# A change to a kernel

A Trainium2 kernel in raw Bass. Each change is traced through the code before it is run; then its result is given, and at the end why.

## The inputs

From the reference program:

~~~python
kernel_name = 'mk_perceiver_d2_seqx_r4_59e694'
~~~

The reference program's inputs, by name, type and shape:

~~~text
x: float32 [1, 128, 256]
ctx_1024: float32 [1, 12544, 256]
mask_Bx1xSxS2_ik1: int32 [1, 1, 128, 12544]
L0_xattn_Wq: float32 [256, 256]
L0_xattn_bq: float32 [256]
L0_xattn_Wk: float32 [256, 256]
L0_xattn_bk: float32 [256]
L0_xattn_Wv: float32 [256, 256]
L0_xattn_bv: float32 [256]
L0_xattn_Wo: float32 [256, 256]
L0_xattn_bo: float32 [256]
L0_attn_wq: float32 [256, 256]
L0_attn_wk: float32 [256, 256]
L0_attn_wv: float32 [256, 256]
L0_attn_wgq: float32 [256, 128]
L0_attn_wgk: float32 [256, 128]
L0_attn_wgv: float32 [256, 128]
L0_attn_r_out_w: float32 [128, 256]
L0_attn_gate_local_w: float32 [16, 16]
L0_attn_gate_remote_w: float32 [16, 16]
L0_attn_w_out: float32 [256, 256]
L0_ffn_W_gate: float32 [256, 8]
L0_ffn_W_in: float32 [8, 256, 1024]
L0_ffn_b_in: float32 [8, 1024]
L0_ffn_W_out: float32 [8, 1024, 256]
L0_ffn_b_out: float32 [8, 256]
L1_xattn_ln_g: float32 [256]
L1_xattn_ln_b: float32 [256]
L1_xattn_Wq: float32 [256, 1024]
L1_xattn_Wkv: float32 [256, 2048]
L1_xattn_Wm: float32 [256, 1024]
L1_xattn_Wo: float32 [1024, 256]
L1_xattn_bo: float32 [256]
L1_attn_Wq: float32 [256, 256]
L1_attn_Wk: float32 [256, 256]
L1_attn_Wv: float32 [256, 256]
L1_attn_Wo: float32 [256, 256]
L1_ffn_Wr: float32 [256, 16]
L1_ffn_br: float32 [16]
L1_ffn_W1: float32 [16, 256, 1024]
L1_ffn_b1: float32 [16, 1024]
L1_ffn_W2: float32 [16, 1024, 256]
L1_ffn_b2: float32 [16, 256]
~~~

## The kernel

This version passes the check below. Parts that the changes do not touch are left out, as marked.

~~~python
import numpy as np
import concourse.bass as bass
from concourse import mybir
from concourse.alu_op_type import AluOpType as ALU
from contextlib import ExitStack
ACT = mybir.ActivationFunctionType
AX = mybir.AxisListType
FP32 = mybir.dt.float32
FP16 = mybir.dt.float16
INT32 = mybir.dt.int32
P = 128
D = 256
DC = D // P
KEYS = 12544
TILES = 7
BLK = TILES * P
NBLK = KEYS // BLK
HEADS = 16
SPLIT = 4
WSCALE = 16.0
MASKED = -1.0e12
HUGE = 3.0e38
HID = 1024
HT = HID // P
SLOTS = 2
class Cross:
    def __init__(self, name, head_dim, feature_cols, masked, sem):
        self.name = name
        self.dv = head_dim
        self.cols = feature_cols
        self.masked = masked
        self.together = 64 // head_dim if head_dim < 64 else 2
        self.width = P // self.together
        self.used = HEADS // self.together * P
        self.heads_per_turn = max(32 // head_dim, 1)
        self.slots = 2 * self.together
        self.before = self.context_groups() + [("natural", 0, t) for t in range(TILES)] \
            + [("keys", x) for x in self.keys_at(-1)]
        self.first, self.body, self.final = ([g for h in range(HEADS) for g in self.period(h, kind)]
                                             for kind in ("first", "body", "final"))
        self.epilogue = [g for h in range(HEADS, HEADS + 4) for g in self.period(h, "final")]
        self.banks = {g: j % 3 for j, g in enumerate(self.body)}
        for k in (0, 1):
            for r in range(2):
                self.banks["probs", HEADS - 2 + k, r] = self.banks["probs", k - 2, r]
        self.banks["factors", 1] = self.banks["factors", -1]
        self.ctx_in = sem(name + "_ctx_in")
        self.ring_full = [sem(f"{name}_ring_full{i}") for i in range(3)]
        self.ring_free = [sem(f"{name}_ring_free{i}") for i in range(3)]
        self.high = sem(name + "_high")
        self.scores = sem(name + "_scores")
        self.blkmax = sem(name + "_blkmax")
        self.negmax = sem(name + "_negmax")
        self.probs = sem(name + "_probs")
        self.shift = sem(name + "_shift")
        self.corr = sem(name + "_corr")
        self.sums = sem(name + "_sums")
        self.pv = sem(name + "_pv")
        self.scaled = sem(name + "_scaled")
        self.acc = sem(name + "_acc")
    def context_groups(self):
        return [("context", c, r) for c in range(DC) for r in range(2)]
    def keys_at(self, h):
        ahead = {7: (h + 1, h + 2), 6: ()}.get(h % 8, (h + 2,))
        return [k % HEADS // self.heads_per_turn for k in ahead if k % self.heads_per_turn == 0]
    def natural_at(self, h):
        tiles = {2: (0,), 3: (1, 2), 4: (3,), 5: (4, 5), 6: (6,)}
        return (1 if h < HEADS // 2 else 0), tiles.get(h % (HEADS // 2), ())
    def context_at(self, h):
        return {7: self.context_groups()[0:2], 8: self.context_groups()[2:3], 9: self.context_groups()[3:4]}.get(h, [])
    def period(self, h, kind):
        last = kind == "final"
        keys = [("keys", x) for x in self.keys_at(h)] if h < HEADS - last else []
        turned = [("probs", h - 2, r) for r in range(2)] if h - 2 < HEADS and not (kind == "first" and h < 2) else []
        half, tiles = self.natural_at(h)
        nat = [("natural", half, t) for t in tiles] if h < (HEADS // 2 if last else HEADS) else []
        if h % 8 != 2:
            return keys + nat[0:1] + turned[0:1] + nat[1:2] + turned[1:2] + ([] if last else self.context_at(h))
        factors = [("factors", h // 8 - 1)] if not (kind == "first" and h == 2) else []
        return keys + turned + factors + nat
    def count(self, b, group, what):
        done = lambda groups: sum(1 for g in groups if what(g))
        upto = lambda groups: done(groups[:groups.index(group) + 1])
        if isinstance(b, int) and b == 0:
            return done(self.before) + upto(self.first)
        if isinstance(b, int) and b == NBLK - 1:
            start = done(self.before + self.first) + (NBLK - 2) * done(self.body)
            if group in self.final:
                return start + upto(self.final)
            return start + done(self.final) + upto(self.epilogue)
        return b * done(self.body) + (done(self.before + self.first) - done(self.body) + upto(self.body))
    def at(self, b, group):
        bank = self.banks[group]
        return bank, self.count(b, group, lambda g: self.banks[g] == bank)
    def at_first(self, group):
        bank = self.banks[group]
        return bank, sum(1 for g in self.before[:self.before.index(group) + 1] if self.banks[g] == bank)
    def high_at(self, b, group):
        return self.count(b, group, lambda g: g[0] in ("natural", "probs", "context"))
    def last_in_banks(self, groups):
        return list({self.banks[g]: g for g in groups}.values())
    def weighted_at(self, h):
        late = self.together + 2
        return (h - late) // self.together if (h - late) % self.together == 0 else None
def perceiver(nc, a, out):
    ctx = ExitStack()
    with ctx:
        def sb(name, shape, dt=FP32):
            return ctx.enter_context(nc.sbuf_tensor(name, shape, dt))
        def sem(name):
            return ctx.enter_context(nc.semaphore(name))
# ... lines 112 to 119 left out
        stages = {}
        def place(name):
            phase, _, step = name.partition(".")
            return (step, shared[step].index(phase) + 1) if step in shared else (name, 1)
        def stage(name):
            key = place(name)[0]
            if key not in stages:
                stages[key] = sem("step_" + key.replace(".", "_"))
            return stages[key]
        X = sb("X", [P, D])
# ... lines 130 to 145 left out
        vals = sb("vals", [P, TILES * 2048], FP16)
        probs = sb("probs", [P, 2, 1024])
        probsT = sb("probsT", [P, 8, 2, BLK], FP16)
# ... lines 149 to 157 left out
        O = sb("O", [P, 1024])
# ... lines 159 to 207 left out
        attn = kflat[:, 4224:4224 + D]
        kflat16 = probsT[:, :, :, :].rearrange("p a b c -> p (a b c)")
        qx = kflat16[:, 0:4096]
        qhi = kflat16[:, 4096:5120]
# ... lines 212 to 218 left out
        gv_nat = kflat[0:64, 3584:3712]
        rem = kflat[:, 3712:3840]
        xpool = kflat[:, 3840:3968].rearrange("p (c n) -> p c n", c=DC)
        k_self = kflat[:, 6144:7168].rearrange("p (t n) -> p t n", t=8)
        v_ext = kflat[:, 2048:2048 + HEADS * 17].rearrange("p (h d) -> p h d", h=HEADS)
        sp_z, sp_a, sp_w, sp_u = (kflat[:, 4096 + 512 * i:4096 + 512 * (i + 1)] for i in range(4))
        wT = wide_b.rearrange("p (w c n) -> p w c n", w=4, c=DC)
        ps_s = ctx.enter_context(nc.psum_tensor("ps_s", [P, 4 * 512], FP32))
        ps_ring = ctx.enter_context(nc.psum_tensor("ps_ring", [P, 2 * 512], FP32))
        ps_o = ctx.enter_context(nc.psum_tensor("ps_o", [P, 2 * 512], FP32))
        ps_s16 = ps_s[:, :].bitcast(FP16)
        RING = (ps_ring[:, 0:512], ps_ring[:, 512:1024], ps_o[:, 512:1024])
        L0 = Cross("x0", 16, 512, True, sem)
        L1 = Cross("x1", 64, 1024, False, sem)
        def by_row(L):
            return factors[:, 0:HEADS * L.width].rearrange("p (h w) -> p h w", h=HEADS)
        def natural(L, t, heads, part):
            per = 2 * L.cols
            v = vals[:, t * per:(t + 1) * per].rearrange("p (h part d) -> p h part d", part=2, d=L.dv)
            return v[:, heads, part, :]
        def natural_group(L, half, t, part):
            units = L.cols // L.dv // 2
            return natural(L, t, slice(half * units, (half + 1) * units), part)
        def stationary(L, t, head, parts):
            unit = head // 8 * 16 + 8 + head % 8 if L is L0 else head
            at = t * 2 * L.cols + unit * 2 * L.dv
            return vals[:, at + parts.start * L.dv:at + parts.stop * L.dv]
        mask_in = sem("mask_in")
        mask_converted = sem("mask_converted")
        mask_ready = sem("mask_ready")
        expert_in = [sem(f"expert_in{s}") for s in range(SLOTS)]
        hid_full = sem("hid_full")
        hid_ready = sem("hid_ready")
        y_full = sem("y_full")
        y_added = sem("y_added")
        loads = {k: sem("load_" + k) for k in ("x", "x0", "x0b", "la", "f0", "x1", "x1big", "la1", "f1")}
        stored = sem("stored")
        act_step = sem("act_step")
        dve_step = sem("dve_step")
        pool_step = sem("pool_step")
        def chunked(w):
            return w.rearrange("(c p) n -> p c n", p=P)
        def row(v, n=D):
            return v.rearrange("(a n) -> a n", a=1).broadcast_to([P, n])
        LOADS = {
# ... lines 264 to 297 left out
        def arrived(eng, key):
            eng.wait_ge(loads[key], 16 * len(LOADS[key]))
        def after(eng, name):
            eng.wait_ge(stage(name), place(name)[1])
        def expert_rounds(eng, E, body):
            body(0)
            with eng.Fori(0, E // SLOTS - 1) as i:
                body(i + 1)
        block = ctx.enter_context(nc.Block())
        @block.sync
        def _(sp):
            def load(key):
                for dst, src in LOADS[key]:
                    with nc.allow_non_contiguous_dma(reason="a bias vector of 256 values as columns"):
                        sp.dma_start(dst, src).then_inc(loads[key], 16)
            def load_bias_rows():
                after(sp, "bvcol")
                load("x0b")
            def ctx_load(L, b):
                sp.dma_start(ctx_nat[:, :, :], ctx_blocks[b]).then_inc(L.ctx_in, 16)
            def mask_load(b):
                sp.dma_start(mask_raw[:, :], mask_blocks[b]).then_inc(mask_in, 16)
            def expert_load(w1, w2, e, slot):
                sp.dma_start(win[:, slot, :, :], w1[e].rearrange("(c p) n -> p c n", p=P)).then_inc(expert_in[slot], 16)
                sp.dma_start(wout[:, slot, :, :], w2[e].rearrange("(t p) n -> p t n", p=P)).then_inc(expert_in[slot], 16)
            def ctx_stream(L):
                bank, seq = L.at_first(L.context_groups()[-1])
                sp.wait_ge(L.ring_full[bank], seq)
                ctx_load(L, 1)
                if L.masked:
                    sp.wait_ge(mask_ready, 1)
                    mask_load(1)
                with sp.Fori(0, NBLK - 2) as i:
                    bank, seq = L.at(i, L.context_groups()[-1])
                    sp.wait_ge(L.ring_full[bank], seq)
                    ctx_load(L, i + 2)
                    if L.masked:
# ... lines 335 to 358 left out
            for s in range(SLOTS):
                sp.wait_ge(y_full, 8 - SLOTS + s + 1)
                expert_load(*w1, s, s)
            ctx_stream(L1)
            with sp.Fori(0, 16 // SLOTS - 1) as i:
                for s in range(SLOTS):
# ... lines 365 to 368 left out
            sp.wait_ge(stored, 16)
        @block.gpsimd
        def _(pool):
            count = [0]
            def link(ins):
                count[0] += 1
                ins.then_inc(pool_step, 1)
                pool.wait_ge(pool_step, count[0])
            link(pool.memset(ident[:, :], 0.0))
            pool.affine_select(out=ident[:, :], in_=ident[:, :], compare_op=ALU.not_equal, fill=1.0, base=0,
                               pattern=[[-1, P]], channel_multiplier=1).then_inc(stage("ident"), 1)
            pool.memset(bvcol[:, :], 0.0).then_inc(stage("bvcol"), 1)
            link(pool.memset(ident16[:, :], 0.0))
            pool.affine_select(out=ident16[:, :], in_=ident16[:, :], compare_op=ALU.not_equal, fill=1.0, base=0,
                               pattern=[[-1, P]], channel_multiplier=1).then_inc(stage("ident16"), 1)
            pool.memset(ones16[:, :], 1.0).then_inc(stage("ones16"), 1)
            link(pool.memset(headmask[:, :], 1.0))
            link(pool.affine_select(out=headmask[:, :], in_=headmask[:, :], compare_op=ALU.is_ge, fill=0.0, base=0,
                                    pattern=[[-16, 8]], channel_multiplier=1))
            pool.affine_select(out=headmask[:, :], in_=headmask[:, :], compare_op=ALU.is_ge, fill=0.0, base=15,
                               pattern=[[16, 8]], channel_multiplier=-1).then_inc(stage("headmask"), 1)
            def mask_convert(b):
                pool.wait_ge(mask_in, (b + 1) * 16)
                pool.tensor_tensor(pad[:, 1:2], headmask[:, 0:1], headmask[:, 1:2], ALU.add)
                pool.tensor_scalar(mask_raw[:, :].bitcast(FP32), mask_raw[:, :], 0.0, -MASKED, ALU.is_equal,
                                   ALU.mult).then_inc(mask_converted, 1)
            after(pool, "headmask")
            mask_convert(0)
            link(pool.memset(window[:, :], 0.0))
            link(pool.affine_select(out=window[:, :], in_=window[:, :], compare_op=ALU.is_ge, fill=-HUGE, base=0,
                                    pattern=[[-1, P]], channel_multiplier=1))
            link(pool.affine_select(out=window[:, :], in_=window[:, :], compare_op=ALU.is_ge, fill=-HUGE, base=63,
                                    pattern=[[1, P]], channel_multiplier=-1))
            link(pool.memset(latmask[:, :], 0.0))
            link(pool.affine_select(out=latmask[:, :], in_=latmask[:, :], compare_op=ALU.is_ge, fill=-HUGE, base=0,
                                    pattern=[[-2, 64]], channel_multiplier=1))
            link(pool.memset(causal[:, :], 1.0))
            link(pool.affine_select(out=causal[:, :], in_=causal[:, :], compare_op=ALU.is_ge, fill=0.0, base=0,
                                    pattern=[[1, P]], channel_multiplier=-1))
            for e in range(16):
                if e < 8:
                    link(pool.memset(rev8[:, e:e + 1], float(8 - e)))
                link(pool.memset(rev16[:, e:e + 1], float(16 - e)))
            pool.memset(rev16[:, 0:1], 16.0).then_inc(stage("consts"), 1)
            with pool.Fori(0, NBLK - 1) as i:
                mask_convert(i + 1)
        @block.scalar
        def _(act):
            count = [0]
            def link(ins):
                count[0] += 1
                ins.then_inc(act_step, 1)
                act.wait_ge(act_step, count[0])
            def ln_root(tag):
                after(act, tag + ".var")
                act.activation(sd[:, 0:1], sd[:, 1:2], ACT.Sqrt).then_inc(stage(tag + ".sd"), 1)
            def leading(L, place, dst, n, scale=1.0):
                bank, seq = place
                act.wait_ge(L.ring_full[bank], seq)
                src = RING[bank][:, 0:n]
                if len(dst.shape) == 3:
                    src = src.rearrange("p (h d) -> p h d", d=L.dv)
                act.activation(dst, src, ACT.Copy, scale=scale).then_inc(L.high, 1)
            def context(L, places):
                for (_, c, r), at in places:
                    leading(L, at, ctxT[:, 0, c, r * 512:(BLK if r else 512)], 384 if r else 512)
            def naturals(L, half, tiles, at):
                for t in tiles:
                    leading(L, at(("natural", half, t)), natural_group(L, half, t, 0), L.cols // 2, 1.0 / WSCALE)
            def keys(L, x, place):
                bank, seq = place
                act.wait_ge(L.ring_full[bank], seq)
                act.activation(kT[:, x % 4, :], RING[bank].bitcast(FP16)[:, 0:BLK], ACT.Copy)\
                   .then_inc(L.ring_free[bank], 1)
            def mask_order(b, kind):
                act.wait_ge(mask_converted, b + 1)
                if kind != "first":
                    act.wait_ge(L0.negmax, b * HEADS)
                act.activation(mask_add[:, :].rearrange("q (t p) -> q t p", p=P),
                               mask_raw[:, :].bitcast(FP32).rearrange("q (p t) -> q t p", t=TILES),
                               ACT.Copy).then_inc(mask_ready, 1)
            def exps(L, b, h, kind):
                if 0 <= h < HEADS or (h == -1 and kind != "first"):
                    k = h % HEADS
                    act.wait_ge(L.negmax, b * HEADS + (h + 1))
                    if k % 8 == 0 and kind != "first":
                        act.wait_ge(L.sums, b * 2 + (k // 8 - 1))
                    src = masked_s[:, k % 2, :] if L.masked else ps_s[:, 1024 * (k % 2):1024 * (k % 2) + BLK]
                    act.activation(probs[:, k % 2, 0:BLK], src, ACT.Exp, bias=negcur[:, k:k + 1],
                                   scale=-1.0 if L.masked else 1.0,
                                   accum_out=rowsum[:, k:k + 1]).then_inc(L.probs, 1)
            def period(L, b, h, kind):
                groups = L.period(h, kind)
                if L.masked and h == 0:
                    mask_order(b, kind)
                exps(L, b, h - 1, kind)
                for g in groups:
                    if g[0] == "keys" and g[1] % 2 == 0:
                        keys(L, g[1], L.at(b, g))
                    if g[0] == "probs":
                        _, k, r = g
                        leading(L, L.at(b, g), probsT[:, k % L.slots, 0, r * 512:(BLK if r else 512)],
                                384 if r else 512)
                    if g[0] == "natural":
                        naturals(L, g[1], (g[2],), lambda g: L.at(b, g))
                if h % 8 == 1 and not (kind == "first" and h == 1):
                    q = (h // 8 + 1) % 2
                    act.wait_ge(L.shift, b * 2 + h // 8)
                    act.activation(by_row(L)[:, 8 * q:8 * q + 8, :],
                                   shift[:, 8 * q:8 * q + 8].unsqueeze(2).broadcast_to([P, 8, L.width]),
                                   ACT.Exp).then_inc(L.corr, 1)
                context(L, [(g, L.at(b, g)) for g in groups if g[0] == "context"])
            def cross(L):
                context(L, [(g, L.at_first(g)) for g in L.context_groups()])
                naturals(L, 0, range(TILES), L.at_first)
                keys(L, 0, L.at_first(("keys", 0)))
                for h in range(HEADS):
                    period(L, 0, h, "first")
                with act.Fori(0, NBLK - 2) as i:
                    for h in range(HEADS):
                        period(L, i + 1, h, "body")
                for h in range(HEADS + 4):
                    period(L, NBLK - 1, h, "final")
            def softmax_exps(tag, src):
                after(act, tag + ".shifted")
                act.activation(src, src, ACT.Exp).then_inc(stage(tag + ".exps"), 1)
            def experts(E, func, bias_cols, base):
                def round_of_experts(i):
                    for j in range(SLOTS):
                        for half in range(2):
                            act.wait_ge(hid_full, i * (2 * SLOTS) + ((base + j) * 2 + half + 1))
                            bank = (j % 2) * 2 + half
                            for t in range(4):
                                m = half * 4 + t
                                ins = act.activation(
                                    hT[:, j % 2, m, :], ps_s[:, bank * 512 + t * P:bank * 512 + (t + 1) * P], func,
                                    bias=bias_cols[:, bass.ds(i * (SLOTS * HT) + (j * HT + m), 1)])
                            ins.then_inc(hid_ready, 1)
                expert_rounds(act, E, round_of_experts)
            ln_root("x0")
            cross(L0)
            ln_root("la")
            softmax_exps("la.local", wide_a)
            softmax_exps("la.lat", lat_s)
            after(act, "la.gates")
            act.activation(gates[:, :], gates[:, :], ACT.Exp, scale=-1.0).then_inc(stage("la.gexp"), 1)
            ln_root("f0")
            after(act, "f0.top")
            act.activation(gate[:, 6, 0:8], gate[:, 5, 0:8], ACT.Exp).then_inc(stage("f0.exp"), 1)
            experts(8, ACT.Gelu, bin_cols, 0)
            ln_root("x1")
            ln_root("xm")
            after(act, "x1.qkT")
            act.activation(k_self, ps_s[:, 1024:2048].rearrange("p (t n) -> p t n", t=8),
                           ACT.Copy).then_inc(stage("x1.k_self"), 1)
            after(act, "x1.proj")
            act.activation(v_self[:, :], ps_o[:, :], ACT.Copy).then_inc(stage("x1.v_self"), 1)
            softmax_exps("x1.self", wide_a)
            cross(L1)
            ln_root("l1")
            after(act, "l1.abs")
            act.activation(sp_u, sp_a, ACT.Exp, scale=-1.0).then_inc(stage("l1.u"), 1)
            after(act, "l1.w")
            act.activation(sp_a, sp_w, ACT.Ln).then_inc(stage("l1.ln"), 1)
# ... lines 533 to 537 left out
        def _(dve):
            count = [0]
            def link(ins):
                count[0] += 1
                ins.then_inc(dve_step, 1)
                dve.wait_ge(dve_step, count[0])
            def layernorm(tag, src, dst, eps=1e-5):
                link(dve.bn_stats(stats[:, :], src))
                link(dve.bn_aggr(meanvar[:, :], stats[:, :]))
                dve.tensor_scalar(sd[:, 1:2], meanvar[:, 1:2], eps, None, ALU.add).then_inc(stage(tag + ".var"), 1)
                after(dve, tag + ".sd")
                link(dve.reciprocal(sd[:, 1:2], sd[:, 0:1]))
                dve.tensor_scalar(dst, src, meanvar[:, 0:1], sd[:, 1:2], ALU.subtract,
                                  ALU.mult).then_inc(stage(tag + ".xn"), 1)
            def take(tag, dst, src):
                after(dve, tag)
                dve.tensor_copy(dst, src).then_inc(stage(tag + ".sb"), 1)
            def trailing(L, place, high, dst, lead, n, scale=1.0):
                bank, _ = place
                dve.wait_ge(L.high, high)
                src = RING[bank][:, 0:n]
                if len(dst.shape) == 3:
                    src = src.rearrange("p (h d) -> p h d", d=L.dv)
                dve.scalar_tensor_tensor(out=dst, in0=src, scalar=scale, in1=lead, op0=ALU.mult,
                                         op1=ALU.subtract).then_inc(L.ring_free[bank], 1)
            def context(L, places):
                for (_, c, r), at, high in places:
                    cut = slice(r * 512, BLK if r else 512)
                    trailing(L, at, high, ctxT[:, 1, c, cut], ctxT[:, 0, c, cut], 384 if r else 512)
            def naturals(L, half, tiles, at, high):
                for t in tiles:
                    g = ("natural", half, t)
                    trailing(L, at(g), high(g), natural_group(L, half, t, 1), natural_group(L, half, t, 0),
                             L.cols // 2, 1.0 / WSCALE)
            def keys(L, x, place):
                bank, seq = place
                dve.wait_ge(L.ring_full[bank], seq)
                dve.tensor_copy(kT[:, x % 4, :], RING[bank].bitcast(FP16)[:, 0:BLK]).then_inc(L.ring_free[bank], 1)
            def maximum(L, b, h, kind):
                n = h % 2
                dve.wait_ge(L.scores, b * HEADS + (h + 1))
                s = ps_s[:, 1024 * n:1024 * n + BLK]
                if L.masked:
                    if h >= 2 or kind != "first":
                        dve.wait_ge(L.probs, b * HEADS + (h - 1))
                    if h == 0:
                        dve.wait_ge(mask_ready, b + 1)
# ... lines 585 to 592 left out
            def rescale(L, b, h):
                halves = b * 2 + h // 8
                q = (h // 8 + 1) % 2
                heads = slice(8 * q, 8 * q + 8)
                outputs = O[:, q * L.used // 2:(q + 1) * L.used // 2]
                dve.wait_ge(L.corr, halves)
                dve.wait_ge(L.probs, b * HEADS + h // 8 * 8)
                dve.tensor_copy(negprev[:, heads], negcur[:, heads])
                dve.tensor_tensor(den[:, heads], den[:, heads], by_row(L)[:, heads, 0], ALU.mult)\
                   .then_inc(L.scaled, 1)
                bank, seq = L.at(b, ("factors", h // 8 - 1))
                dve.wait_ge(L.ring_full[bank], seq)
                dve.tensor_tensor(outputs, outputs, RING[bank][:, 0:L.used // 2], ALU.mult)\
                   .then_inc(L.ring_free[bank], 1)
                dve.wait_ge(L.scaled, halves)
                dve.tensor_tensor(den[:, heads], den[:, heads], rowsum[:, heads], ALU.add).then_inc(L.sums, 1)
            def period(L, b, h, kind):
                groups = L.period(h, kind)
                halves = b * 2 + h // 8
                last_half = not (kind == "first" and h < 8)
                q = (h // 8 + 1) % 2
                heads = slice(8 * q, 8 * q + 8)
                outputs = O[:, q * L.used // 2:(q + 1) * L.used // 2]
                for g in groups:
                    if g[0] == "keys" and g[1] % 2 == 1:
                        keys(L, g[1], L.at(b, g))
                if h < HEADS:
                    maximum(L, b, h, kind)
                if h % 8 == 0 and last_half:
                    dve.wait_ge(L.negmax, b * HEADS + h)
                    dve.tensor_tensor(shift[:, heads], negcur[:, heads], negprev[:, heads],
                                      ALU.subtract).then_inc(L.shift, 1)
                for g in groups:
                    if g[0] == "probs":
                        _, k, r = g
                        cut = slice(r * 512, BLK if r else 512)
                        trailing(L, L.at(b, g), L.high_at(b, g), probsT[:, k % L.slots, 1, cut],
                                 probsT[:, k % L.slots, 0, cut], 384 if r else 512)
                    if g[0] == "factors":
                        rescale(L, b, h)
                    if g[0] == "natural":
                        naturals(L, g[1], (g[2],), lambda g: L.at(b, g), lambda g: L.high_at(b, g))
                if h % 8 == 3 and last_half:
                    bank, seq = L.at(b, ("factors", h // 8 - 1))
                    dve.wait_ge(L.ring_free[bank], seq)
                    dve.wait_ge(L.sums, halves)
                    dve.wait_ge(L.pv, halves)
                    start = q * L.used // 2 % 512
                    dve.tensor_tensor(outputs, outputs, ps_o[:, start:start + L.used // 2], ALU.add)\
                       .then_inc(L.acc, 1)
                    dve.wait_ge(L.acc, halves)
                context(L, [(g, L.at(b, g), L.high_at(b, g)) for g in groups if g[0] == "context"])
            def cross(L):
                context(L, [(g, L.at_first(g), i + 1) for i, g in enumerate(L.context_groups())])
                naturals(L, 0, range(TILES), L.at_first, lambda g: L.before.index(g) + 1)
                if L is L1:
                    keys(L, 1, L.at_first(("keys", 1)))
                for h in range(HEADS):
                    period(L, 0, h, "first")
                with dve.Fori(0, NBLK - 2) as i:
                    for h in range(HEADS):
                        period(L, i + 1, h, "body")
                for h in range(HEADS + 4):
                    period(L, NBLK - 1, h, "final")
            def split_weights(parts):
                for src, lo, n in parts:
                    link(dve.tensor_scalar(w16[:, :, 0, lo:lo + n], src, WSCALE, None, ALU.mult))
                    ins = dve.scalar_tensor_tensor(out=w16[:, :, 1, lo:lo + n], in0=src, scalar=WSCALE,
                                                   in1=w16[:, :, 0, lo:lo + n], op0=ALU.mult, op1=ALU.subtract)
                return ins
            def divide(L, tag):
                used = L.used
                link(dve.reciprocal(den[:, :], den[:, :]))
                dve.tensor_copy(by_row(L), den[:, :].unsqueeze(2).broadcast_to([P, HEADS, L.width]))\
                   .then_inc(stage(tag + ".rden"), 1)
                after(dve, tag + ".rden_rows")
                return dve.tensor_tensor(O[:, 0:used], O[:, 0:used], ps_s[:, 0:used], ALU.mult)
            def head_queries(src, e, dst):
                return dve.tensor_tensor(dst, src.unsqueeze(1).broadcast_to([P, 8, P]),
                                         headmask[:, :].unsqueeze(2).broadcast_to([P, 8, P]), ALU.mult)
            def softmax_head(tag, s, heads, keys, negmax, sums):
                s3 = s.rearrange("p (h k) -> p h k", h=heads)
                link(dve.tensor_reduce(negmax, s3, AX.X, ALU.max, negate=True))
                dve.tensor_tensor(s3, s3, negmax.unsqueeze(2).broadcast_to([P, heads, keys]),
                                  ALU.add).then_inc(stage(tag + ".shifted"), 1)
                after(dve, tag + ".exps")
                link(dve.tensor_reduce(sums, s3, AX.X, ALU.add))
# ... lines 680 to 720 left out
                def round_of_experts(i):
                    for j in range(SLOTS):
                        e = i * SLOTS + (base + j)
                        dve.wait_ge(y_full, e + 1)
                        dve.scalar_tensor_tensor(out=X[:, :], in0=ps_o[:, (j % 2) * 512:(j % 2) * 512 + D],
                                                 scalar=comb[:, bass.ds(i * SLOTS + j, 1)], in1=X[:, :],
                                                 op0=ALU.mult, op1=ALU.add).then_inc(y_added, 1)
                        dve.wait_ge(y_added, e + 1)
                expert_rounds(dve, E, round_of_experts)
            def add_projection(tag, src, bias_row=None):
                after(dve, tag)
                if bias_row is not None:
                    link(dve.tensor_tensor(X[:, :], X[:, :], rows[:, bias_row, :], ALU.add))
                link(dve.tensor_tensor(X[:, :], X[:, :], src, ALU.add))
# ... lines 735 to 871 left out
            cross(L1)
            divide(L1, "x1").then_inc(stage("x1.done"), 1)
            add_projection("x1.out", ps_o[:, 0:D], BO1)
            layernorm("l1", X[:, :], xn[:, :])
# ... lines 876 to 918 left out
        def _(pe):
            def turn(src, dst, n):
                for t in range(n):
                    ins = pe.transpose(dst[:, t * P:(t + 1) * P], src[:, t * P:(t + 1) * P], ident[:, :])
                return ins
            def project(dst, lhs, rhs, chunks=DC):
                for c in range(chunks):
                    ins = pe.matmul(dst, lhs(c), rhs(c), start=c == 0, stop=c == chunks - 1)
                return ins
            def turn_norm(tag, ready, src):
                after(pe, ready)
                turn(src, ps_ring[:, 0:D], DC).then_inc(stage(tag), 1)
            RANGES = ((0, SPLIT), (SPLIT, TILES))
            def claim(L, place):
                bank, seq = place
                if not (isinstance(seq, int) and seq == 1):
                    pe.wait_ge(L.ring_free[bank], seq - 1)
                return RING[bank]
            def filled(L, place, ins):
                ins.then_inc(L.ring_full[place[0]], 1)
            def out_of_ring(L, places):
                for bank, seq in places:
                    pe.wait_ge(L.ring_free[bank], seq)
            def context(L, g, at):
                _, c, r = g
                dst = claim(L, at)
                t0, t1 = RANGES[r]
                for t in range(t0, t1):
                    ins = pe.transpose(dst[:, (t - t0) * P:(t - t0 + 1) * P], ctx_nat[:, t, c * P:(c + 1) * P],
                                       ident[:, :])
                filled(L, at, ins)
            def project_keys(L, half, t, at):
                w = L.cols // 2
                dst = claim(L, at)[:, 0:w]
                bias = L is L0
                passes = [(c, x, y) for c in range(DC) for x, y in ((0, 0), (0, 1), (1, 0))]
                for i, (c, x, y) in enumerate(passes):
                    ins = pe.matmul(dst, ctxT[:, x, c, t * P:(t + 1) * P], w16[:, c, y, half * w:(half + 1) * w],
                                    start=i == 0, stop=i == len(passes) - 1 and not bias)
                if bias:
                    ins = pe.matmul(dst[:, 0:P], ones16[:, :], bk16[:, half * P:(half + 1) * P], start=False, stop=True)
                filled(L, at, ins)
            def turn_keys(L, x, at, block):
                dst = claim(L, at).bitcast(FP16)
                if x * L.heads_per_turn % 8 == 0:
                    half = x * L.heads_per_turn // 8
                    tiles = L.last_in_banks([("natural", half, t) for t in range(TILES)])
                    out_of_ring(L, [block(g) for g in tiles if L.banks[g] != at[0]])
                if L is L0:
                    first_col = x // 4 * 512 + x % 4 * 64
                    pe.transpose(dst[:, 0:P], vals[:, first_col:first_col + P], ident16[:, :])
                else:
                    first_col = x * P
                for t in range(TILES):
                    o = t * 2 * L.cols + first_col
                    if L is L0:
                        for copy in range(2):
                            ins = pe.transpose(dst[64 * copy:64 * copy + 64, t * P:(t + 1) * P], vals[:, o:o + 64],
                                               ident16[:, :])
                    else:
                        ins = pe.transpose(dst[:, t * P:(t + 1) * P], vals[:, o:o + P], ident16[:, :])
                filled(L, at, ins)
            def scores(L, b, h, kind):
                n = h % 2
                x = h // L.heads_per_turn
                if h >= 2:
                    if h % L.heads_per_turn == 0:
                        out_of_ring(L, [L.at(b, ("keys", x))])
                elif kind == "first":
                    out_of_ring(L, [L.at_first(("keys", x))])
                else:
                    out_of_ring(L, [L.at(b - 1, ("keys", x))])
                if h >= 2 or kind != "first":
                    pe.wait_ge(L.negmax if L.masked else L.probs, b * HEADS + (h - 1))
                passes = 1 if L is L0 else 2
                for t0, t1 in RANGES:
                    for i in range(passes):
                        ins = pe.matmul(ps_s[:, 1024 * n + t0 * P:1024 * n + t1 * P], q16[:, h, i, :],
                                        kT[:, x % 4, t0 * P:t1 * P], start=i == 0, stop=i == passes - 1)
                ins.then_inc(L.scores, 1)
            def weighted(L, b, h, g):
                if h > 0:
                    out_of_ring(L, [L.at(b, ("probs", h - 3, r)) for r in range(2)])
                else:
                    out_of_ring(L, [L.at(b - 1, ("probs", HEADS - 3, r)) for r in range(2)])
                groups = HEADS // L.together
                in_half = g % (groups // 2)
                halves = b * 2 + (h - L.together - 2) // 8
                if in_half == 0 and not (isinstance(halves, int) and halves == 0):
                    pe.wait_ge(L.acc, halves)
                both = slice(0, 2)
                passes = ((both, 0), (both, 1)) if L is L0 else ((slice(0, 1), 0), (slice(0, 1), 1), (slice(1, 2), 0))
                start = g % groups * P % 512
                for t in range(TILES):
                    for i, (v, p) in enumerate(passes):
                        for k in range(L.together):
                            head = (g * L.together + k) % HEADS
                            ins = pe.matmul(ps_o[k * L.width:(k + 1) * L.width, start:start + P],
                                            stationary(L, t, head, v),
                                            probsT[:, head % L.slots, p, t * P:(t + 1) * P],
                                            start=t == 0 and i == 0,
                                            stop=t == TILES - 1 and i == len(passes) - 1)
                if in_half == groups // 2 - 1:
                    ins.then_inc(L.pv, 1)
            def period(L, b, h, kind):
                groups = L.period(h, kind)
                last_half = not (kind == "first" and h < 8)
                if h < HEADS:
                    scores(L, b, h, kind)
                group = L.weighted_at(h)
                if kind == "first" and group is not None and group < 0:
                    group = None
                for g in groups:
                    at = L.at(b, g)
                    if g[0] == "keys":
                        turn_keys(L, g[1], at, lambda g: L.at(b, g))
                    if g[0] == "probs":
                        _, k, r = g
                        t0, t1 = RANGES[r]
                        if r == 0:
                            pe.wait_ge(L.probs, b * HEADS + (h - 1))
                        filled(L, at, turn(probs[:, k % 2, t0 * P:t1 * P], claim(L, at), t1 - t0))
                    if g[0] == "factors":
                        half_groups = HEADS // L.together // 2
# ... lines 1043 to 1057 left out
            def per_row(groups, dst):
                for i, g in enumerate(groups):
                    ins = pe.transpose(dst[:, i * P:(i + 1) * P], factors[:, g * P:(g + 1) * P], ident[:, :])
                return ins
            def cross(L):
                pe.wait_ge(L.ctx_in, 16)
                for g in L.context_groups():
                    context(L, g, L.at_first(g))
                out_of_ring(L, [L.at_first(c) for c in L.last_in_banks(L.context_groups())])
                for t in range(TILES):
                    project_keys(L, 0, t, L.at_first(("natural", 0, t)))
                for x in L.keys_at(-1):
                    turn_keys(L, x, L.at_first(("keys", x)), L.at_first)
                for h in range(HEADS):
                    period(L, 0, h, "first")
                with pe.Fori(0, NBLK - 2) as i:
                    for h in range(HEADS):
                        period(L, i + 1, h, "body")
                for h in range(HEADS + 4):
                    period(L, NBLK - 1, h, "final")
            def experts(tag, E, base):
# ... lines 1079 to 1082 left out
                pe.matmul(ps_o[:, 512:512 + D], combT[0:E, :], b_out[0:E, :], start=True,
                          stop=True).then_inc(stage(tag + ".bias_ps"), 1)
                after(pe, tag + ".bias.sb")
                after(pe, tag + ".bias_used")
                def round_of_experts(i):
                    for j in range(SLOTS):
# ... lines 1089 to 1091 left out
                        for half in range(2):
                            if not fresh:
                                pe.wait_ge(hid_ready, e * 2 + (half - 3))
                            for t in range(4):
                                m = half * 4 + t
# ... lines 1097 to 1102 left out
                        for half in range(2):
                            pe.wait_ge(hid_ready, e * 2 + (half + 1))
                            for t in range(4):
                                m = half * 4 + t
# ... lines 1107 to 1148 left out
            pe.matmul(ps_ring[:, 0:512], qT[:, 4, :], kflat[:, 2048:2560], start=True,
                      stop=True).then_inc(stage("la.scores"), 1)
            after(pe, "la.local.exps")
            turn(wide_a, ps_s, HEADS).then_inc(stage("la.turned"), 1)
            after(pe, "la.turned.sb")
            for h in range(HEADS):
# ... lines 1155 to 1169 left out
            pe.matmul(ps_ring[:, 512:512 + D], qT[:, 0, :], la_rout[:, :], start=True,
                      stop=True).then_inc(stage("la.rproj"), 1)
            turn_norm("la.attnT", "la.attn", xn)
            after(pe, "la.attnT.sb")
# ... lines 1174 to 1206 left out
            after(pe, "x1.self.exps")
            turn(wide_a, ps_s, HEADS).then_inc(stage("x1.turned"), 1)
            after(pe, "x1.turned.sb")
            after(pe, "x1.v_self")
# ... lines 1211 to 1263 left out
_OUT_SHAPE = (1, P, D)
def kernel(**inputs):
# ... lines 1266 to 1269 left out
    for name, value in inputs.items():
        v = np.ascontiguousarray(value)
        arrays[f"in_{name}_dram"] = v
        args[name] = nc.dram_tensor(f"in_{name}_dram", v.shape, mybir.dt.from_np(v.dtype), kind="ExternalInput").ap()
    out = nc.dram_tensor("out_0_dram", _OUT_SHAPE, FP32, kind="ExternalOutput").ap()
# ... lines 1275 to 1278 left out
~~~

## The check

Each version is built for the chip and then run in the instruction-level simulator with its race detector on. The run must end, and the outputs must be finite and agree with the reference within bounds. A version can fail by a data race, a semaphore race, a deadlock, NaN or inf, wrong values, a read of memory that it has not written, or a refusal by the build. The simulator fills memory that was never written with NaN and refuses most reads of bytes that still belong to an earlier tile.

## Change 1, to the kernel above

~~~diff
--- before.py
+++ after.py
@@ -24,11 +24,12 @@
 HT = HID // P
 SLOTS = 2
 class Cross:
-    def __init__(self, name, head_dim, feature_cols, masked, sem):
+    def __init__(self, name, head_dim, feature_cols, masked, whole, sem):
         self.name = name
         self.dv = head_dim
         self.cols = feature_cols
         self.masked = masked
+        self.whole = whole
         self.together = 64 // head_dim if head_dim < 64 else 2
         self.width = P // self.together
         self.used = HEADS // self.together * P
@@ -96,7 +97,8 @@
         bank = self.banks[group]
         return bank, sum(1 for g in self.before[:self.before.index(group) + 1] if self.banks[g] == bank)
     def high_at(self, b, group):
-        return self.count(b, group, lambda g: g[0] in ("natural", "probs", "context"))
+        halved = ("natural", "context") if self.whole else ("natural", "probs", "context")
+        return self.count(b, group, lambda g: g[0] in halved)
     def last_in_banks(self, groups):
         return list({self.banks[g]: g for g in groups}.values())
     def weighted_at(self, h):
@@ -228,20 +230,23 @@
         ps_o = ctx.enter_context(nc.psum_tensor("ps_o", [P, 2 * 512], FP32))
         ps_s16 = ps_s[:, :].bitcast(FP16)
         RING = (ps_ring[:, 0:512], ps_ring[:, 512:1024], ps_o[:, 512:1024])
-        L0 = Cross("x0", 16, 512, True, sem)
-        L1 = Cross("x1", 64, 1024, False, sem)
+        L0 = Cross("x0", 16, 512, True, True, sem)
+        L1 = Cross("x1", 64, 1024, False, False, sem)
+        values0 = vals[:, TILES * 1024:].bitcast(FP32).rearrange("p (t h d) -> p t h d", t=TILES, h=HEADS)
+        probsT0 = probsT[:, :, :, :].rearrange("p a b c -> p a (b c)").bitcast(FP32)
         def by_row(L):
             return factors[:, 0:HEADS * L.width].rearrange("p (h w) -> p h w", h=HEADS)
         def natural(L, t, heads, part):
-            per = 2 * L.cols
+            per = L.cols if L.whole else 2 * L.cols
             v = vals[:, t * per:(t + 1) * per].rearrange("p (h part d) -> p h part d", part=2, d=L.dv)
             return v[:, heads, part, :]
         def natural_group(L, half, t, part):
-            units = L.cols // L.dv // 2
+            units = (8 if L.whole else L.cols // L.dv // 2)
             return natural(L, t, slice(half * units, (half + 1) * units), part)
         def stationary(L, t, head, parts):
-            unit = head // 8 * 16 + 8 + head % 8 if L is L0 else head
-            at = t * 2 * L.cols + unit * 2 * L.dv
+            if L.whole:
+                return values0[:, t, head, :]
+            at = t * 2 * L.cols + head * 2 * L.dv
             return vals[:, at + parts.start * L.dv:at + parts.stop * L.dv]
         mask_in = sem("mask_in")
         mask_converted = sem("mask_converted")
@@ -378,6 +383,7 @@
             pool.affine_select(out=ident[:, :], in_=ident[:, :], compare_op=ALU.not_equal, fill=1.0, base=0,
                                pattern=[[-1, P]], channel_multiplier=1).then_inc(stage("ident"), 1)
             pool.memset(bvcol[:, :], 0.0).then_inc(stage("bvcol"), 1)
+            pool.memset(vals[:, TILES * 1024:].bitcast(FP32), 0.0).then_inc(stage("values0"), 1)
             link(pool.memset(ident16[:, :], 0.0))
             pool.affine_select(out=ident16[:, :], in_=ident16[:, :], compare_op=ALU.not_equal, fill=1.0, base=0,
                                pattern=[[-1, P]], channel_multiplier=1).then_inc(stage("ident16"), 1)
@@ -434,7 +440,22 @@
                     leading(L, at, ctxT[:, 0, c, r * 512:(BLK if r else 512)], 384 if r else 512)
             def naturals(L, half, tiles, at):
                 for t in tiles:
-                    leading(L, at(("natural", half, t)), natural_group(L, half, t, 0), L.cols // 2, 1.0 / WSCALE)
+                    place = at(("natural", half, t))
+                    if not L.whole:
+                        leading(L, place, natural_group(L, half, t, 0), L.cols // 2, 1.0 / WSCALE)
+                        continue
+                    bank, seq = place
+                    act.wait_ge(L.ring_full[bank], seq)
+                    act.activation(natural_group(L, half, t, 0), RING[bank][:, 0:P].rearrange("p (h d) -> p h d", d=L.dv),
+                                   ACT.Copy, scale=1.0 / WSCALE)
+                    act.activation(values0[:, t, half * 8:half * 8 + 8, 0:L.dv],
+                                   RING[bank][:, P:2 * P].rearrange("p (h d) -> p h d", d=L.dv),
+                                   ACT.Copy, scale=1.0 / WSCALE).then_inc(L.high, 1)
+            def turned(L, k, r, place):
+                bank, seq = place
+                act.wait_ge(L.ring_full[bank], seq)
+                act.activation(probsT0[:, k % L.slots, 0:512], RING[bank][:, 0:512], ACT.Copy)\
+                   .then_inc(L.ring_free[bank], 1)
             def keys(L, x, place):
                 bank, seq = place
                 act.wait_ge(L.ring_full[bank], seq)
@@ -453,6 +474,9 @@
                     act.wait_ge(L.negmax, b * HEADS + (h + 1))
                     if k % 8 == 0 and kind != "first":
                         act.wait_ge(L.sums, b * 2 + (k // 8 - 1))
+                    if L.whole and (h == -1 or h >= 2 or kind != "first"):
+                        bank, seq = L.at(b - 1 if h == -1 else b, ("probs", k - 2, 1))
+                        act.wait_ge(L.ring_full[bank], seq)
                     src = masked_s[:, k % 2, :] if L.masked else ps_s[:, 1024 * (k % 2):1024 * (k % 2) + BLK]
                     act.activation(probs[:, k % 2, 0:BLK], src, ACT.Exp, bias=negcur[:, k:k + 1],
                                    scale=-1.0 if L.masked else 1.0,
@@ -467,8 +491,11 @@
                         keys(L, g[1], L.at(b, g))
                     if g[0] == "probs":
                         _, k, r = g
-                        leading(L, L.at(b, g), probsT[:, k % L.slots, 0, r * 512:(BLK if r else 512)],
-                                384 if r else 512)
+                        if not L.whole:
+                            leading(L, L.at(b, g), probsT[:, k % L.slots, 0, r * 512:(BLK if r else 512)],
+                                    384 if r else 512)
+                        elif r == 0:
+                            turned(L, k, r, L.at(b, g))
                     if g[0] == "natural":
                         naturals(L, g[1], (g[2],), lambda g: L.at(b, g))
                 if h % 8 == 1 and not (kind == "first" and h == 1):
@@ -506,6 +533,7 @@
                             ins.then_inc(hid_ready, 1)
                 expert_rounds(act, E, round_of_experts)
             ln_root("x0")
+            after(act, "values0")
             cross(L0)
             ln_root("la")
             softmax_exps("la.local", wide_a)
@@ -568,7 +596,11 @@
                 for t in tiles:
                     g = ("natural", half, t)
                     trailing(L, at(g), high(g), natural_group(L, half, t, 1), natural_group(L, half, t, 0),
-                             L.cols // 2, 1.0 / WSCALE)
+                             P if L.whole else L.cols // 2, 1.0 / WSCALE)
+            def turned(L, k, r, place):
+                bank, seq = place
+                dve.wait_ge(L.ring_full[bank], seq)
+                dve.tensor_copy(probsT0[:, k % L.slots, 512:BLK], RING[bank][:, 0:384]).then_inc(L.ring_free[bank], 1)
             def keys(L, x, place):
                 bank, seq = place
                 dve.wait_ge(L.ring_full[bank], seq)
@@ -626,8 +658,11 @@
                     if g[0] == "probs":
                         _, k, r = g
                         cut = slice(r * 512, BLK if r else 512)
-                        trailing(L, L.at(b, g), L.high_at(b, g), probsT[:, k % L.slots, 1, cut],
-                                 probsT[:, k % L.slots, 0, cut], 384 if r else 512)
+                        if not L.whole:
+                            trailing(L, L.at(b, g), L.high_at(b, g), probsT[:, k % L.slots, 1, cut],
+                                     probsT[:, k % L.slots, 0, cut], 384 if r else 512)
+                        elif r == 1:
+                            turned(L, k, r, L.at(b, g))
                     if g[0] == "factors":
                         rescale(L, b, h)
                     if g[0] == "natural":
@@ -965,12 +1000,12 @@
                     tiles = L.last_in_banks([("natural", half, t) for t in range(TILES)])
                     out_of_ring(L, [block(g) for g in tiles if L.banks[g] != at[0]])
                 if L is L0:
-                    first_col = x // 4 * 512 + x % 4 * 64
+                    first_col = x * 64
                     pe.transpose(dst[:, 0:P], vals[:, first_col:first_col + P], ident16[:, :])
                 else:
                     first_col = x * P
                 for t in range(TILES):
-                    o = t * 2 * L.cols + first_col
+                    o = t * (L.cols if L.whole else 2 * L.cols) + first_col
                     if L is L0:
                         for copy in range(2):
                             ins = pe.transpose(dst[64 * copy:64 * copy + 64, t * P:(t + 1) * P], vals[:, o:o + 64],
@@ -1007,15 +1042,16 @@
                 if in_half == 0 and not (isinstance(halves, int) and halves == 0):
                     pe.wait_ge(L.acc, halves)
                 both = slice(0, 2)
-                passes = ((both, 0), (both, 1)) if L is L0 else ((slice(0, 1), 0), (slice(0, 1), 1), (slice(1, 2), 0))
+                passes = ((both, 0),) if L.whole else ((slice(0, 1), 0), (slice(0, 1), 1), (slice(1, 2), 0))
                 start = g % groups * P % 512
                 for t in range(TILES):
                     for i, (v, p) in enumerate(passes):
                         for k in range(L.together):
                             head = (g * L.together + k) % HEADS
+                            moving = (probsT0[:, head % L.slots, t * P:(t + 1) * P] if L.whole
+                                      else probsT[:, head % L.slots, p, t * P:(t + 1) * P])
                             ins = pe.matmul(ps_o[k * L.width:(k + 1) * L.width, start:start + P],
-                                            stationary(L, t, head, v),
-                                            probsT[:, head % L.slots, p, t * P:(t + 1) * P],
+                                            stationary(L, t, head, v), moving,
                                             start=t == 0 and i == 0,
                                             stop=t == TILES - 1 and i == len(passes) - 1)
                 if in_half == groups // 2 - 1:
~~~

### Trace

**Step 1. The diff in order.**
- `Cross` gains `whole`; L0 is `True`, L1 is `False`.
- `high_at` drops "probs" when whole.
- `values0` is a fp32 view of the upper half of `vals`; `probsT0` is a fp32 view of `probsT`.
- `natural`, `natural_group` and `stationary` get new strides.
- Pool clears `values0` and increments `stage("values0")`.
- ACT `naturals` becomes two activations with one `L.high`; `turned` copies bank 0:512 and increments `ring_free`.
- `exps` gains a `ring_full` wait; ACT period handles r=0; ACT waits on `values0`.
- DVE `naturals` takes P columns; DVE `turned` copies r=1.
- PE `turn_keys` columns change; `weighted` makes one fp32 pass.

**Step 2. Shapes.** `vals` has 14336 fp16. `vals[:, 7168:]` is 7168 fp16 = 3584 fp32 = 7*16*32. For L0, dv=16, together=4 and width=32, so `values0[:, t, head, :]` is 32 columns and fills `ps_o[k*32:(k+1)*32]`. Keys take 7*512 = 3584 fp16, below 7168, so the views are disjoint. `probsT` has 2*896 fp16 per slot = 896 fp32, with 8 slots; `t*P` reaches 896. The copies 0:512 and 512:896 cover it. Element alignment holds, and both matmul operands are fp32 in SBUF.

**Step 3. Feature layout.** `project_keys` gives 256 columns per half. The bias goes to `dst[:, 0:P]`, the keys, and values are P:2P. The old `stationary` unit (`head // 8 * 16 + 8 + head % 8`) agrees. ACT writes key units half*8..+8 and values for heads half*8..+8, dims 0:16. DVE's low key part uses `RING[:, 0:128]` and the same units. Dims 16:32 hold zeros from Pool; earlier those rows held the low part that was added later, so zero rows leave the sum unchanged. Values are scaled by 1/16 as before.

**Step 4. Who writes the zeros before PE reads them?** `memset(...).then_inc(stage("values0"), 1)`, then `after(act, "values0")` ahead of `cross(L0)`. ACT then writes values, and PE reaches `weighted` only past `ring_free` waits downstream of ACT. That is a transitive order. Whether a prologue load or scratch view shares upper `vals` is in left-out lines; `kflat16` is visibly a view of `probsT`, and the printed lines show no prologue writer of `vals`. The risk stays small but unclosed. One more semaphore is allocated; the total cannot be formed.

**Step 5. Two activations, one `L.high`.** DVE reads what the first wrote, yet waits on the second's increment. Does that suffice? The Trainium skill's PSUM page calls the ScalarE queue strict FIFO, and the engine streams one instruction's elements after another's. The second activation touches other bytes, with no read of the first's output. The expert loop depends on the same property: four activations write `hT`, the last increments `hid_ready`, and PE consumes them all. No fault follows. DVE enters the bank only after `high`, so ACT and DVE do not read one bank together.

**Step 6. `L.high` counts.** Before the loop: 4 contexts and 7 naturals give 11 increments; DVE waits i+1 and index+1, up to 11. In the periods, ACT increments only for natural and context, matching `halved`. For block 0, natural (1,0) at h=2 gets 11+1 = 12. A full body has 14 naturals and 4 contexts, so 18 per block, the same on both sides.

**Step 7. `ring_free` counts.** Each probs group must free its bank once. r=0 is freed by ACT, and r=1 by DVE (`elif r == 1`); none is freed twice. PE refills a bank only after `ring_free >= seq-1`, so increments by different engines on one semaphore are serialised. r=0 and r=1 use different banks.

**Step 8. Overwriting `probs` in `exps`.** ACT formerly waited for both transposes; now `turned` waits for r=0 only. Can head k overwrite `probs[k%2]` while PE reads (k-2, 1)? The new wait covers it.
- Block 0, head 2, period 3: `at(0, ("probs",0,1))`, filled in period 2.
- Heads 0 and 1 in block 0 have no predecessor, and the condition skips them.
- Body, head 0, period 1: ("probs",-2,1) at b, filled in period 0. Head 1 uses ("probs",-1,1), filled in period 1, read in period 2.
- Body, h=-1: k=15, ("probs",13,1) at b-1, filled in period 15 of the previous block. In the first trip b-1 is the symbolic i=0, and the formula adds `first - body + upto(body)`. The groups missing from `first` come early, so the count at group 13 is exact.
- Block 13, period 0: b-1=12, general formula. Period 16: ("probs",13,1) is in `final`.

Hang? The awaited fill is in PE's previous period, where ACT formerly waited for it even earlier. No cycle is added.

**Step 9. RAW in `weighted`.** h=6, group 0, heads 0..3: PE waits for ring_free of (3,0) and (3,1). ACT frees r=0 of heads 0..3 in order and DVE frees r=1 in order, so the two waits cover every slot piece. At h=14, slots of heads 8..11 were reused after group 0 ran; PE's later fill is what ACT and DVE wait on. At h=2 of the next block, group -1 waits for ("probs",-1,r), the same pattern. For the values, ACT's probs free comes after its earlier value writes.

**Step 10. `turn_keys` columns.** Head pair x sits at x*64, since a head is 32 fp16; half 1 starts at 256 = 4*64. Real transposes read 64 columns. The leading full transpose reads 128: x=3 reads 192:320 and x=7 reads 448:576, which enters tile 1, heads 0 and 1. Does this race with the next block's natural (0,1)? That group is projected in period 11 and x=7 turns in period 12. From natural (0,1) the order is nat1, probs(9,0), nat2, probs(9,1), keys 7. With `j % 3`, probs(9,1) takes nat1's bank and `claim` waits for its free, which implies ACT's and DVE's writes to tile 1. Closed. For x=3 at h=4, columns 256:320 come from natural (1,0) at h=2; nat (1,2) in period 3 reclaims that bank. Closed, and block 0 has those bytes written. The last block writes no half 0 late. The leading output is overwritten by later transposes.

**Step 11. Overwriting values.** ACT writes `values0` after the natural group's `ring_full`, the same event that gated the old value writes. Where `weighted` sits in the PE period is left out, but the heads and halves involved are unchanged. Accumulation still starts at t=0 and stops at t=6, per quadrant; `ps_o` columns 0:512 stay apart from the third ring bank. With one pass, i is 0 and both flags are right.

**Step 12. Weighing.** No printed line yields a fault. The riskiest new accesses are the x=7 transpose into tile 1, closed by the claim for probs(9,1), and the `probs` overwrite, closed by `act.wait_ge(L.ring_full[bank], seq)`. Hidden aliasing of upper `vals` is the remaining doubt. The forecast is a pass.

Verdict before the run: it passes the check (chance of passing: 82 in 100).

### Result

The version passed the check. It also gave the right result on a Trainium2 chip.

## Why change 1 passed

A near version failed with a data race:

~~~text
RaceCondition: Single-core race (core 0)
WRITE(probs) without proper synchronization with prior op READ(probs) which is PE instruction #169, but this WRITE is only synchronized with PE instructions through #168.
Prior Instruction I-3877 :  PE Matmult wait:S[x0_ring_free1]>=4 out=[dt.float32@ps_ring_set+512:[[1024, 128], [1, 128]]] in=[dt.float32@ident_set:[[128, 128], [1, 128]], dt.float32@probs_set+1536:[[2048, 128], [1, 128]]] start_tensor_calc=True stop_tensor_calc=True is_transpose=True tile_size=(128, 128) tile_position=(0, 0) 
[cut]
~~~

From that version to this one:

~~~diff
--- before.py
+++ after.py
@@ -475,4 +475,7 @@
                     if k % 8 == 0 and kind != "first":
                         act.wait_ge(L.sums, b * 2 + (k // 8 - 1))
+                    if L.whole and (h == -1 or h >= 2 or kind != "first"):
+                        bank, seq = L.at(b - 1 if h == -1 else b, ("probs", k - 2, 1))
+                        act.wait_ge(L.ring_full[bank], seq)
                     src = masked_s[:, k % 2, :] if L.masked else ps_s[:, 1024 * (k % 2):1024 * (k % 2) + BLK]
                     act.activation(probs[:, k % 2, 0:BLK], src, ACT.Exp, bias=negcur[:, k:k + 1],
~~~

The easiest place to break is `probs[k % 2]`, which head k's exp overwrites while PE may still be transposing head k-2. In the kernel before the change, ACT's `leading` waited on `ring_full` for both r=0 and r=1, so it had seen both transposes end. Now ACT's `turned` runs only for `r == 0`, and DVE copies r=1.

The `negmax` wait does not replace the lost one. In its period DVE runs `maximum` before its r=1 copy, so that count can arrive before the r=1 transpose ends. The three added lines wait for `ring_full` of `("probs", k - 2, 1)`, which PE increments on that group's last transpose.

The near version lacks only those lines. Its message names a PE transpose reading `probs_set+1536`, which is slot 1, column 512: the r=1 range. It writes at `ps_ring_set+512`, bank 1. The WRITE was ordered only through #168, while the READ is #169. Head 1's r=1 group fits: it lands in bank 1 directly after natural (1,2), whose `ring_full` ACT waits on. The writer is cut from the message; it is likely head 3's exp.

The deciding rule, that a write must be ordered after an earlier engine's read, comes from the message. The counts come from the code. The near version on a chip: not run.

The trace in hindsight. The forecast was right. Step 8 decided it: it saw that ACT no longer waits for r=1 and checked the new wait for block 0, the body, `h=-1` across blocks, and period 16. Those counts recompute, as do the 11, 12 and 18 of step 6 and the bank reuse of step 10. 

Step 5 rested on an inference: strict FIFO does not itself state completion order. Step 3's claim that the low rows are added later, step 4's prologue aliasing and step 11's place of `weighted` rested on left-out lines. The result settles aliasing, semaphore space and values for this version. On ACT's order it shows only that the checker accepted it and the chip's output was right.

To carry over. When the copies out of PSUM are divided between two engines, check which later overwrite of the transposes' source relied on the wait that one engine gave up, and recount its replacement for the first block, the loop and the block boundary.
